# A change to a kernel

A Trainium2 kernel in raw Bass. Each change is traced through the code before it is run; then its result is given, and at the end why.

## The inputs

From the reference program:

~~~python
kernel_name = 'mk_seq_preln_d1_jaxref_r4_6a69b6'
~~~

The reference program's inputs, by name, type and shape:

~~~text
L0_attn_x: float32 [2, 1024, 512]
L0_attn_w_qkv: float32 [512, 1536]
L0_attn_w_out: float32 [512, 512]
L0_attn_decay_param: float32 [16]
L0_ffn_gate_w: float32 [512, 8]
L0_ffn_w_gate: float32 [8, 512, 352]
L0_ffn_w_up: float32 [8, 512, 352]
L0_ffn_w_down: float32 [8, 352, 512]
L0_ffn_sw_gate: float32 [512, 704]
L0_ffn_sw_up: float32 [512, 704]
L0_ffn_sw_down: float32 [704, 512]
~~~

## The kernel

This version passes the check below. Parts that the changes do not touch are left out, as marked.

~~~python
from contextlib import ExitStack
import concourse.bass as bass
from concourse import mybir
P = 128
F32 = mybir.dt.float32
F32R = mybir.dt.float32r
I32 = mybir.dt.int32
U32 = mybir.dt.uint32
ALU = mybir.AluOpType
ACT = mybir.ActivationFunctionType
AX_X = mybir.AxisListType.X
LN_EPS = 1e-5
DEN_EPS = 1e-6
def preln_decay_attention_moe(nc, x, w_qkv, w_out, decay, gate_w, w_gate, w_up, w_down,
                              sw_gate, sw_up, sw_down, out):
    B, S, D = x.shape
    T = B * S
    HEADS = decay.shape[0]
    DH = D // HEADS
    E, _, F = w_gate.shape
    KC = D // P
    NT = T // P
    BLK = 512
    TPB = BLK // P
    NB = T // BLK
    BPS = S // BLK
    HALVES = sw_gate.shape[1] // F
    assert HALVES == 2 and NT % 4 == 0 and D == BLK
    FROWS = [min(P, F - P * c) for c in range((F + P - 1) // P)]
    FC = len(FROWS)
    TOPK = 2
    JOBS = (TOPK * T - E) // P + E
    JOBS -= 1 if (TOPK * T + E * (P - 1)) // P < JOBS else 0
    JW = JOBS + JOBS % 2
# ... lines 35 to 37 left out
    with ExitStack() as ctx:
        def sb(name, shape, dt=F32, stack=ctx):
            return stack.enter_context(nc.sbuf_tensor(name, shape, dt))
        def psum(name, shape, dt=F32, stack=ctx):
            return stack.enter_context(nc.psum_tensor(name, shape, dt))
        def sem(name):
            return ctx.enter_context(nc.semaphore(name))
        ident = sb("ident", [P, P])
        gw = sb("gw", [P, KC, E])
        logits = sb("logits", [P, NT, E])
# ... lines 48 to 69 left out
        xn = asb("xn", [P, D])
# ... lines 71 to 84 left out
        at_l = asb("at_l", [P, KC, BLK], F32R)
        x2 = asb("x2", [P, 2, D])
        xn2 = asb("xn2", [P, 2, D])
        xn2T = asb("xn2T", [P, KC, P])
# ... lines 89 to 94 stand in the diff
        x_job = msb("x_job", [P, 2, D])
        xT = msb("xT", [P, 2, KC, P])
        silu = msb("silu", [P, 2, F])
# ... lines 98 to 113 stand in the diff
        row_b = msb("row_b", [P, NT])
        tab_a = msb("tab_a", [P, NT, E])
        score = msb("score", [P, NT, E])
        top = msb("top", [P, NT, 8])
        top_i = msb("top_i", [P, NT, 8], U32)
        top_f = msb("top_f", [P, TOPK, NT])
        pick = msb("pick", [P, TOPK, NT, E])
        picked = msb("picked", [P, NT, E])
        count = msb("count", [P, E, NT])
        upto = msb("upto", [P, E, NT])
        base = msb("base", [P, E, NT])
        slot_e = msb("slot_e", [P, NT, E])
        jobs_f = msb("jobs_f", [P, E])
        jobs_i = msb("jobs_i", [P, E], I32)
        jobs_end = msb("jobs_end", [P, E])
        jobs_beg = msb("jobs_beg", [P, E])
        slot_f = msb("slot_f", [P, TOPK, NT])
        slot_i = msb("slot_i", [P, TOPK * NT], I32)
        slot_ji = msb("slot_ji", [P, TOPK * NT], I32)
        slot_pi = msb("slot_pi", [P, TOPK * NT], I32)
        slot_j = msb("slot_j", [P, TOPK * NT])
        slot_p = msb("slot_p", [P, TOPK * NT])
        hot_p = msb("hot_p", [P, 2, P])
        hot_j = msb("hot_j", [P, 2, 2, JW])
        past = msb("past", [P, JW, E])
        job_ef = msb("job_ef", [P, JW])
        job_e = msb("job_e", [P, JW], I32)
        job_tok1 = msb("job_tok1", [P, JW])
        job_pad = msb("job_pad", [P, JW])
        job_tok = msb("job_tok", [P, JW], I32)
        job_w = msb("job_w", [P, JW])
        idx_in = msb("idx_in", [P, 2], I32)
# ... lines 146 to 148 left out
        turn = psum("turn", [P, KC, P], stack=pa)
        RING = 5
        ring = [psum(f"ring{i}", [P, BLK], stack=pa) for i in range(RING)]
        ps_den = psum("ps_den", [P, BLK], stack=pa)
        ps_gate = psum("ps_gate", [P, NT, 4 * E], stack=pa)
        pa.close()
        pm = ExitStack()
# ... lines 156 to 177 stand in the diff
        v_item = lambda n, c: items[(n, c, "v")]
        release = []
        def bank(eng, freed_by, value):
            m = len(release)
# ... lines 182 to 190 left out
        def _(pe):
            def split_product(ps, pairs):
# ... lines 193 to 195 left out
                for i, (a, b) in enumerate(steps):
                    ins = pe.matmul(ps, a, b, start=(i == 0), stop=(i == len(steps) - 1))
                return ins
# ... lines 199 to 202 left out
            def turn_x1(t):
# ... lines 204 to 206 left out
                for k in chunks:
                    ins = pe.transpose(turn[:, k, :], xn[:, k * P:(k + 1) * P], ident[:, :])
                ins.then_inc(s["turned1"], 1)
            def project(n, c, z):
# ... lines 211 to 213 left out
                ps = bank(pe, freed, i + 1)
                pairs = []
                for k in chunks:
                    cols = slice(z * D + c * P, z * D + (c + 1) * P)
                    pairs.append(((wq_h[:, k, cols], wq_l[:, k, cols]), (xnT_h[:, n % 2, k, :], xnT_l[:, n % 2, k, :])))
                split_product(ps[:, :], pairs).then_inc(s[name + "_mm"], 1)
# ... lines 220 to 226 left out
            def expand(n):
                pe.wait_ge(s["rden_s"], n + 1)
                for c in chunks:
                    items[(n, c, "ex")] = len(release)
                    ps = bank(pe, "a_s", n * KC + c + 1)
                    pe.matmul(ps[:, :], of_head[:, c, :], rden[:, :], start=True, stop=True).then_inc(s["ex_mm"], 1)
            def output(n, j):
# ... lines 234 to 237 left out
                ps = bank(pe, "x2_s", n * TPB + j + 1)
                tok = slice(j * P, (j + 1) * P)
                split_product(ps[:, :], [((at_h[:, k, tok], at_l[:, k, tok]), (wo_h[:, k, :], wo_l[:, k, :]))
                                         for k in chunks]).then_inc(s["out_mm"], 1)
            def turn_x2(t):
# ... lines 243 to 245 left out
                for k in chunks:
                    ins = pe.transpose(turn[:, k, :], xn2[:, t % 2, k * P:(k + 1) * P], ident[:, :])
                ins.then_inc(s["turned2"], 1)
            def gate(t):
# ... lines 250 to 252 left out
                for k in chunks:
                    ins = pe.matmul(ps_gate[:, t, 0:E], xn2T[:, k, :], gw[:, k, :], start=(k == 0),
                                    stop=(k == KC - 1))
                ins.then_inc(s["gate_mm"], 1)
# ... lines 257 to 311 left out
            gate((NB - 1) * TPB - 1)
            expand(NB - 1)
            for j in range(TPB):
                output(NB - 1, j)
# ... lines 316 to 339 stand in the diff
                    pe.wait_ge(s["hidT_s"], u)
# ... lines 341 to 418 stand in the diff
                if t >= 2:
                    sp.wait_ge(s["xn1"], t - 1)
                sp.dma_start(x_in[:, t % 2, :], xf[t * P:(t + 1) * P, :]).then_inc(s[f"xl{t % 2}"], 16)
            def load_res(t):
# ... lines 423 to 432 left out
            for k in chunks:
# ... lines 434 to 438 left out
            for c in chunks:
                if c == 0:
                    sp.wait_ge(s["w_lo"], KC)
                sp.dma_start(w_raw[:, 0:D], w_out[c * P:(c + 1) * P, :]).then_inc(s["w_out_in"], 16)
                sp.wait_ge(s["w_lo"], KC + c + 1)
            sp.dma_start(gw[:, :, :], gate_w.rearrange("(k p) e -> p k e", p=P)).then_inc(s["gw_in"], 16)
# ... lines 445 to 457 left out
            shared = [(sg[:, :, :], sw_gate.rearrange("(k p) f -> p k f", p=P)),
                      (su[:, :, :], sw_up.rearrange("(k p) f -> p k f", p=P))]
            for h in range(HALVES):
                r0 = h * F
                full = (FC - 1) * P
                shared += [(sd[:, h, 0:FC - 1, :], sw_down[r0:r0 + full, :].rearrange("(c p) d -> p c d", p=P)),
                           (sd[0:FROWS[-1], h, FC - 1, :], sw_down[r0 + full:r0 + F, :])]
            def load_job_x(t):
                if t >= 2:
                    sp.wait_ge(s["turned_x"], t - 1)
                sp.dma_start(x_job[:, t % 2, :], xn2_d[t * P:(t + 1) * P, :]).then_inc(s[f"xin{t % 2}"], 16)
            load_job_x(0)
            load_job_x(1)
            for dst, src in shared:
                sp.dma_start(dst, src).then_inc(s["shared_in"], 16)
            for e in range(E):
                full = (FC - 1) * P
                sp.dma_start(wg[:, e], w_gate[e].rearrange("(k p) f -> p k f", p=P)).then_inc(s["routed_in"], 16)
                sp.dma_start(wu[:, e], w_up[e].rearrange("(k p) f -> p k f", p=P)).then_inc(s["routed_in"], 16)
                sp.dma_start(wd[:, e, 0:FC - 1, :], w_down[e, 0:full, :].rearrange("(c p) d -> p c d", p=P))\
                  .then_inc(s["routed_in"], 16)
                sp.dma_start(wd[0:FROWS[-1], e, FC - 1, :], w_down[e, full:F, :]).then_inc(s["routed_in"], 16)
            for t in range(2, NT):
# ... lines 481 to 488 stand in the diff
            def const(ins):
                step[0] += 1
                ins.then_inc(s["cst_a"], 1)
                pool.wait_ge(s["cst_a"], step[0])
            def band(ap, pattern, base, mult):
                const(pool.affine_select(out=ap, in_=ap, compare_op=ALU.is_ge, fill=0.0, base=base,
                                         pattern=pattern, channel_multiplier=mult))
            for g in range(P // DH):
                pool.dma_start(dec[g * DH:(g + 1) * DH, :], bass.AP(decay.tensor, g, [[0, DH], [P // DH, KC]]),
                               allow_slow_non_contiguous=True).then_inc(s["dec_in"], 16)
            const(pool.memset(ident[:, :], 0.0))
            const(pool.affine_select(out=ident[:, :], in_=ident[:, :], compare_op=ALU.not_equal, fill=1.0,
                                     base=0, pattern=[[-1, P]], channel_multiplier=1))
            const(pool.memset(neg_half[:, :], -0.5))
            pool.nop().then_inc(s["consts"], 1)
            def rstd_of(mv, ve, rs, gate, value, got, done):
                pool.wait_ge(s[gate], value)
                pool.tensor_scalar(ve, mv, LN_EPS, None, ALU.add).then_inc(s[got], 1)
# ... lines 507 to 517 left out
            for ap, pat in ((head_of, [[P, KC], [-DH, HEADS]]),):
                const(pool.memset(ap[:, :, :], 1.0))
                band(ap[:, :, :], pat, 0, 1)
                band(ap[:, :, :], [[-a, b] for a, b in pat], DH - 1, -1)
            const(pool.memset(of_head[:, :, :], 1.0))
# ... lines 523 to 537 left out
            const(pool.memset(zeros[:, :], 0.0))
            for ap in (out, xn2_d):
                for a in range(8):
                    pool.dma_start(ap[T:ROWS, a * (D // 8):(a + 1) * (D // 8)], zeros[:, :])\
                        .then_inc(s["pad_out"], 16)
            const(pool.memset(ones[:, :], 1.0))
            const(pool.memset(tri[:, :], 1.0))
            band(tri[:, :], [[1, P]], -1, -1)
# ... lines 546 to 554 stand in the diff
                return s[f"yo{(t - 1) % 2}"], 16 * ((t - 1) // 2 + 1)
            def add_shared(t):
                pool.wait_ge(s["y_s"], t + 1)
                pool.dma_start(out[t * P:(t + 1) * P, :], y_job[:, t % 2, :], accum_op=ALU.add)\
                    .then_inc(s[f"yo{t % 2}"], 16)
            def gather(r, b):
                pool.tensor_copy(idx_in[:, b:b + 1], job_tok[:, bass.ds(r, 1)]).then_inc(s["idxg_s"], 1)
                seen, free = pool.to_reg(r + 1), pool.to_reg(NT + r - 1)
                pool.wait_ge(s["xn2_out0"], 8 * NT)
                pool.wait_ge(s["idxg_s"], seen)
                pool.wait_ge(s["turned_x"], free)
                pool.indirect_dma_start(x_job[:, b, :], None, xn2_d[:, :],
                                        bass.IndirectOffsetOnAxis(idx_in[:, b:b + 1], 0))\
                    .then_inc(s[f"gin{b}"], 16)
            def scatter(r, b):
                pool.wait_ge(s[f"yo{1 - b}"], 16 * (NT // 2) + 8 * (r + b))
                pool.tensor_copy(idx_out[:, b:b + 1], job_tok[:, bass.ds(r, 1)]).then_inc(s["idxs_s"], 1)
                seen, ready = pool.to_reg(r + 1), pool.to_reg(NT + r + 1)
                pool.wait_ge(s["x2_out0"], 8 * NT)
                pool.wait_ge(s["idxs_s"], seen)
# ... lines 575 to 597 stand in the diff
            act.activation(dec[:, :], dec[:, :], ACT.Exp, scale=-1.0).then_inc(s["dec_e"], 1)
            def hi_x(t):
                act.wait_ge(s["turned1"], t + 1)
                if t >= 2 * TPB:
                    act.wait_ge(s["q_mm"], KC * (t // TPB - 1))
                n, j = t // TPB, t % TPB
                act.copy(xnT_h[:, n % 2, :, j * P:(j + 1) * P], turn[:, :, :]).then_inc(s["hi1"], 1)
            def hi_w(k):
                if k < KC:
                    act.wait_ge(s["w_in"], 16 * (k + 1))
                    act.copy(wq_h[:, k, :], w_raw[:, :]).then_inc(s["w_hi"], 1)
                else:
                    act.wait_ge(s["w_out_in"], 16 * (k - KC + 1))
                    act.copy(wo_h[:, k - KC, :], w_raw[:, 0:D]).then_inc(s["w_hi"], 1)
# ... lines 612 to 621 left out
            def hi_a(n, c):
# ... lines 623 to 626 left out
                act.copy(at_h[:, c, :], num[:, n % 2, c, :]).then_inc(s["ah_s"], 1)
            def move_xn2T(t):
# ... lines 629 to 631 left out
                act.copy(xn2T[:, :, :], turn[:, :, :]).then_inc(s["xn2T_s"], 1)
# ... lines 633 to 642 left out
            for n in blocks:
# ... lines 644 to 653 left out
                if n:
                    for c in chunks:
# ... lines 656 to 668 left out
            for c in chunks:
                hi_a(NB - 1, c)
            for t in range((NB - 1) * TPB, NT):
                move_xn2T(t)
            def move_xT(t, b):
# ... lines 674 to 680 stand in the diff
            def move_y(t, b, first=False):
# ... lines 682 to 711 stand in the diff
            def link(ins):
                loc[0] += 1
                ins.then_inc(s["d_route"], 1)
                dve.wait_ge(s["d_route"], loc[0])
            dve.wait_ge(s["dec_e"], 1)
            dve.tensor_scalar(dec[:, :], dec[:, :], 1.0, None, ALU.add).then_inc(s["dec_1"], 1)
            dve.wait_ge(s["dec_1"], 1)
            dve.reciprocal(dec[:, :], dec[:, :]).then_inc(s["dec_ok"], 1)
# ... lines 720 to 727 left out
            def norm_x(t):
# ... lines 729 to 733 left out
                dve.tensor_scalar(xn[:, :], x_in[:, b, :], mean_var[:, b, 0:1], rstd[:, b:b + 1],
                                  ALU.subtract, ALU.mult).then_inc(s["xn1"], 1)
            def lo_x(t):
                n, j = t // TPB, t % TPB
                at = (slice(None), n % 2, slice(None), slice(j * P, (j + 1) * P))
# ... lines 739 to 741 left out
            def lo_w(k):
# ... lines 743 to 746 left out
                else:
                    dve.tensor_tensor(wo_l[:, k - KC, :], w_raw[:, 0:D], wo_h[:, k - KC, :].bitcast(F32),
                                      ALU.subtract).then_inc(s["w_lo"], 1)
            def states(n, c):
# ... lines 751 to 757 left out
                dve.scalar_tensor_tensor(out=phi_k[:, :], in0=exp_z[:, 0, :], scalar=1.0, in1=relu_z[:, 0, :],
                                         op0=ALU.min, op1=ALU.add).then_inc(s["phik_s"], 1)
# ... lines 760 to 766 left out
                dve.tensor_tensor_scan(run_k[:, :], dcol, phi_k[:, :], 0.0 if start else carry[:, 0, c:c + 1],
                                       ALU.mult, ALU.add).then_inc(s["sk_s"], 1)
                dve.wait_ge(s["kv_s"], i + 1)
                dve.tensor_tensor_scan(run_kv[:, :], dcol, kv[:, :], 0.0 if start else carry[:, 1, c:c + 1],
                                       ALU.mult, ALU.add).then_inc(s["skv_s"], 1)
# ... lines 772 to 906 left out
            norm_2(NT - 1)
            dve.wait_ge(s["gate_mm"], NT)
            dve.tensor_copy(logits[:, :, :], ps_gate[:, :, 0:E]).then_inc(s["logit_s"], 1)
# ... lines 910 to 989 stand in the diff
            def weigh_y(r, b):
# ... lines 991 to 1021 stand in the diff
        'L0_ffn_w_up', 'L0_ffn_w_down', 'L0_ffn_sw_gate', 'L0_ffn_sw_up', 'L0_ffn_sw_down']
def kernel(**inputs):
    import numpy as _np
# ... lines 1025 to 1033 left out
    B, S, D = inputs['L0_attn_x'].shape
    args.append(nc.dram_tensor("out_dram", (B * S + 128, D), _mybir.dt.float32, kind="ExternalOutput").ap())
    preln_decay_attention_moe(nc, *args)
    r = _run(nc, [arrays], core_ids=[0])
    return r.results[0]["out_dram"][:B * S].reshape(B, S, D)
~~~

## The check

Each version is built for the chip and then run in the instruction-level simulator with its race detector on. The run must end, and the outputs must be finite and agree with the reference within bounds. A version can fail by a data race, a semaphore race, a deadlock, NaN or inf, wrong values, a read of memory that it has not written, or a refusal by the build. The simulator fills memory that was never written with NaN and refuses most reads of bytes that still belong to an earlier tile.

## Change 1, to the kernel above

~~~diff
--- before.py
+++ after.py
@@ -89,6 +89,9 @@
         attn.close()
         moe = ExitStack()
         msb = lambda name, shape, dt=F32: sb(name, shape, dt, moe)
+        sg = msb("sg", [P, KC, HALVES * F])
+        su = msb("su", [P, KC, HALVES * F])
+        sd = msb("sd", [P, HALVES, FC, D])
         wg = msb("wg", [P, E, KC, F])
         wu = msb("wu", [P, E, KC, F])
         wd = msb("wd", [P, E, FC, D])
@@ -98,16 +101,14 @@
         hid = msb("hid", [P, 2, F])
         hidT = msb("hidT", [P, 2, FC, P])
         y_job = msb("y_job", [P, 2, D])
-        sg = msb("sg", [P, KC, HALVES * F])
-        su = msb("su", [P, KC, HALVES * F])
-        sd = msb("sd", [P, HALVES, FC, D])
         tri = msb("tri", [P, P])
         ones = msb("ones", [P, P])
         zeros = msb("zeros", [P, D // 8])
         iota_e = msb("iota_e", [P, E])
         iota_j = msb("iota_j", [P, JW])
         iota_p = msb("iota_p", [P, P])
-        token_1 = msb("token_1", [P, NT])
+        token_1 = msb("token_1", [P, TOPK, NT])
+        choice_w = msb("choice_w", [P, TOPK, NT])
         spare = msb("spare", [P, 1])
         not_first = msb("not_first", [P, E, NT])
         row_a = msb("row_a", [P, NT])
@@ -156,22 +157,26 @@
         turn_x = psum("turn_x", [P, KC, P], stack=pm)
         turn_h = psum("turn_h", [P, 4, P], stack=pm)
         ps_g = [psum(f"ps_g{i}", [P, 512], stack=pm) for i in range(2)]
-        ps_y = [psum(f"ps_y{i}", [P, D], stack=pm) for i in range(2)]
         ps_u = [psum(f"ps_u{i}", [P, 512], stack=pm) for i in range(2)]
+        ps_y = psum("ps_y", [P, D], stack=pm)
+        ps_rt = psum("ps_rt", [P, 512], stack=pm)
         pm.close()
         names = """w_in w_out_in w_hi w_lo consts dec_in dec_e dec_1 dec_ok gw_in xl0 xl1 stat1 var1 veps1 rstd1
             xn1 turned1 hi1 lo1 k_mm v_mm q_mm k_act q_act phik_s kv_s sk_s skv_s carry_s phiq_s qk_s num_s
             den_mm den_max rden_s ex_mm a_s ah_s al_s out_mm xr0 xr1 x2_s stat2 var2 veps2 rstd2_s xn2_s
             turned2 xn2T_s gate_mm logit_s x2_out0 x2_out1 xn2_out0 xn2_out1 pad_out cst_a cst_b
-            shared_in routed_in d_route rt_exp rt_exp_in rank_mm picked_s hot_s acc_mm tables_s
-            xin0 xin1 gin0 gin1 turned_x xT_s gu_mm silu_s hid_s turned_h hidT_s y_mm y_s idxg_s idxs_s yo0 yo1""".split()
+            shared_in routed_in d_route rt_exp rt_exp_in picked_s hot_s route_mm tables_s
+            xin0 xin1 gin0 gin1 turned_x xT_s g_mm u_mm silu_s hid_s turned_h hidT_s y_mm y_s idxg_s idxs_s yo0 yo1""".split()
         s = {n: sem(n) for n in names}
         block = ctx.enter_context(nc.Block())
         blocks = range(NB)
         chunks = range(KC)
-        ps_rank, ps_acc = ps_g[0], ps_g[1]
+        ps_rank, ps_acc = ps_rt[:, 0:2 * P], ps_rt[:, 2 * P:2 * P + 2 * JW]
         SHARED_DMAS = 2 + 2 * HALVES
         ROUTED_DMAS = 4 * E
+        FIRST_TABLE = 4
+        LAST_TABLE = FIRST_TABLE + TOPK * NT // 4 - 1
+        assert JOBS % 2 == 1 and FIRST_TABLE % 2 == 0 and LAST_TABLE % 2 == 1 and LAST_TABLE < NT - 3
         items = {}
         k_item = lambda n, c: items[(n, c, "k")]
         q_item = lambda n, c: items[(n, c, "q")]
@@ -316,24 +321,30 @@
             for t in range((NB - 1) * TPB, NT):
                 turn_x2(t)
                 gate(t)
-            def turn_job(t, b, first=False, routed=None):
-                if routed is None:
-                    pe.wait_ge(s[f"xin{b}"], 8 * (t - b) + 16)
-                else:
-                    pe.wait_ge(s[f"gin{b}"], 8 * (routed - b) + 16)
+            def turn_job(t, b, sem_in, n_in, first=False):
+                pe.wait_ge(s[f"{sem_in}{b}"], 8 * (n_in - b) + 16)
                 if not first:
                     pe.wait_ge(s["xT_s"], t)
                 for k in chunks:
                     ins = pe.transpose(turn_x[:, k, :], x_job[:, b, k * P:(k + 1) * P], ident[:, :])
                 ins.then_inc(s["turned_x"], 1)
-            def gate_up(u, b, t, tb, w_g, w_u, first=False):
+            def turn_tile(t, b, first=False):
+                turn_job(t, b, "xin", t, first)
+            def turn_gathered(r, b):
+                turn_job(NT + r, b, "gin", r)
+            def gate_product(u, b, t, tb, w, first=False):
                 pe.wait_ge(s["xT_s"], t + 1)
                 if not first:
+                    pe.wait_ge(s["silu_s"], u - 1)
+                for k in chunks:
+                    ins = pe.matmul(ps_g[b][:, 0:F], xT[:, tb, k, :], w(k), start=(k == 0), stop=(k == KC - 1))
+                ins.then_inc(s["g_mm"], 1)
+            def up_product(u, b, tb, w, first=False):
+                if not first:
                     pe.wait_ge(s["hid_s"], u - 1)
-                for ps, w in ((ps_g[b], w_g), (ps_u[b], w_u)):
-                    for k in chunks:
-                        ins = pe.matmul(ps[:, 0:F], xT[:, tb, k, :], w(k), start=(k == 0), stop=(k == KC - 1))
-                ins.then_inc(s["gu_mm"], 1)
+                for k in chunks:
+                    ins = pe.matmul(ps_u[b][:, 0:F], xT[:, tb, k, :], w(k), start=(k == 0), stop=(k == KC - 1))
+                ins.then_inc(s["u_mm"], 1)
             def turn_hidden(u, b, first=False):
                 pe.wait_ge(s["hid_s"], u + 1)
                 if not first:
@@ -341,78 +352,105 @@
                 for c, rows in enumerate(FROWS):
                     ins = pe.transpose(turn_h[0:rows, c, :], hid[:, b, c * P:c * P + rows], ident[:, :])
                 ins.then_inc(s["turned_h"], 1)
-            def down(u, b, t, tb, w_d, start, stop, first=False):
+            def down_product(u, b, t, w, start, stop, first=False):
                 pe.wait_ge(s["hidT_s"], u + 1)
                 if start and not first:
-                    pe.wait_ge(s["y_s"], t - 1)
+                    pe.wait_ge(s["y_s"], t)
                 for c, rows in enumerate(FROWS):
-                    ins = pe.matmul(ps_y[tb][:, :], hidT[0:rows, b, c, :], w_d(c, rows),
+                    ins = pe.matmul(ps_y[:, :], hidT[0:rows, b, c, :], w(c, rows),
                                     start=(start and c == 0), stop=(stop and c == FC - 1))
                 if stop:
                     ins.then_inc(s["y_mm"], 1)
-            def gate_up_shared(u, half, t, tb, first=False):
+            def shared_unit(half):
                 cols = slice(half * F, (half + 1) * F)
-                gate_up(u, half, t, tb, lambda k: sg[:, k, cols], lambda k: su[:, k, cols], first)
-            def down_shared(u, half, t, tb, first=False, first_y=False):
-                turn_hidden(u, half, first)
-                down(u, half, t, tb, lambda c, rows: sd[0:rows, half, c, :], half == 0, half == 1, first_y)
-            def gate_up_routed(r, b):
+                return lambda k: sg[:, k, cols], lambda k: su[:, k, cols]
+            def routed_unit(r):
                 e = pe.value_load(job_e[0:1, bass.ds(r, 1)], min_val=0, max_val=E - 1)
-                gate_up(HALVES * NT + r, b, NT + r, b, lambda k: wg[:, e, k, :], lambda k: wu[:, e, k, :])
-                return e
-            def down_routed(r, b):
-                e = pe.value_load(job_e[0:1, bass.ds(r, 1)], min_val=0, max_val=E - 1)
-                u = HALVES * NT + r
-                turn_hidden(u, b)
-                down(u, b, NT + r, b, lambda c, rows: wd[0:rows, e, c, :], True, True)
+                return lambda k: wg[:, e, k, :], lambda k: wu[:, e, k, :]
             def rank_tokens():
                 pe.wait_ge(s["picked_s"], 1)
-                pe.matmul(ps_rank[:, 0:P], tri[:, :], picked[:, :, :].rearrange("p t e -> p (t e)"),
-                          start=True, stop=True)
-                pe.matmul(ps_rank[:, P:2 * P], ones[:, :], picked[:, :, :].rearrange("p t e -> p (t e)"),
-                          start=True, stop=True).then_inc(s["rank_mm"], 1)
-            def slot_tables():
-                n = TOPK * NT
-                for m in range(n):
-                    pe.wait_ge(s["hot_s"], m + 1)
-                    pe.matmul(ps_acc[:, 0:2 * JW], hot_p[:, m % 2, :], hot_j[:, m % 2].rearrange("p a j -> p (a j)"),
-                              start=(m == 0), stop=(m == n - 1)).then_inc(s["acc_mm"], 1)
-            pe.wait_ge(s["logit_s"], 1)
-            turn_job(0, 0, True)
-            pe.wait_ge(s["cst_b"], 1)
-            rank_tokens()
-            slot_tables()
+                flat = picked[:, :, :].rearrange("p t e -> p (t e)")
+                pe.matmul(ps_rank[:, 0:P], tri[:, :], flat, start=True, stop=True).then_inc(s["route_mm"], 1)
+                pe.matmul(ps_rank[:, P:2 * P], ones[:, :], flat, start=True, stop=True).then_inc(s["route_mm"], 1)
+            def table_product(m, b, start=False, stop=False):
+                pe.wait_ge(s["hot_s"], m + 1)
+                pe.matmul(ps_acc[:, :], hot_p[:, b, :], hot_j[:, b].rearrange("p a j -> p (a j)"),
+                          start=start, stop=stop).then_inc(s["route_mm"], 1)
+            def tile_steps(t, b, routing, first=False, last=False):
+                u = 2 * t
+                gate_w, up_w = shared_unit(1)
+                gate_product(u + 1, 1, t, b, gate_w, first)
+                turn_hidden(u, 0, first)
+                up_product(u + 1, 1, b, up_w, first)
+                if last:
+                    turn_gathered(0, 1 - b)
+                else:
+                    turn_tile(t + 1, 1 - b)
+                down_product(u, 0, t, lambda c, rows: sd[0:rows, 0, c, :], True, False, first)
+                routing(0)
+                if last:
+                    gate_w, up_w = routed_unit(0)
+                else:
+                    gate_w, up_w = shared_unit(0)
+                gate_product(u + 2, 0, t + 1, 1 - b, gate_w)
+                turn_hidden(u + 1, 1)
+                up_product(u + 2, 0, 1 - b, up_w)
+                if last:
+                    turn_gathered(1, b)
+                down_product(u + 1, 1, t, lambda c, rows: sd[0:rows, 1, c, :], False, True)
+                routing(1)
+            no_routing = lambda half: None
+            turn_tile(0, 0, True)
             pe.wait_ge(s["shared_in"], 16 * SHARED_DMAS)
+            gate_w, up_w = shared_unit(0)
+            gate_product(0, 0, 0, 0, gate_w, True)
+            up_product(0, 0, 0, up_w, True)
+            tile_steps(0, 0, no_routing, first=True)
+            tile_steps(1, 1, lambda half: rank_tokens() if half == 0 else None)
+            tile_steps(2, 0, no_routing)
+            tile_steps(3, 1, no_routing)
+            def open_tables(half):
+                for j in range(2):
+                    table_product(2 * half + j, j, start=(half == 0 and j == 0))
+            def close_tables(half):
+                for j in range(2):
+                    m = TOPK * NT - 4 + 2 * half + j
+                    table_product(m, j, stop=(half == 1 and j == 1))
+            tile_steps(FIRST_TABLE, 0, open_tables)
+            tile_steps(FIRST_TABLE + 1, 1, lambda half: [table_product(4 + 2 * half + j, j) for j in range(2)])
+            with pe.Fori(FIRST_TABLE // 2 + 1, LAST_TABLE // 2) as i:
+                for b in range(2):
+                    t = 2 * i + b
+                    tile_steps(t, b, lambda half: [table_product(4 * (t - FIRST_TABLE) + 2 * half + j, j)
+                                                   for j in range(2)])
+            tile_steps(LAST_TABLE - 1, 0, lambda half: [table_product(TOPK * NT - 8 + 2 * half + j, j)
+                                                        for j in range(2)])
+            tile_steps(LAST_TABLE, 1, close_tables)
+            with pe.Fori((LAST_TABLE + 1) // 2, NT // 2 - 1) as i:
+                for b in range(2):
+                    tile_steps(2 * i + b, b, no_routing)
+            tile_steps(NT - 2, 0, no_routing)
+            pe.wait_ge(s["routed_in"], 16 * ROUTED_DMAS)
             pe.wait_ge(s["tables_s"], 1)
-            gate_up_shared(0, 0, 0, 0, True)
-            def two_tiles(i, first=False, last=False):
-                u, t = 4 * i, 2 * i
-                gate_up_shared(u + 1, 1, t, 0, first)
-                down_shared(u, 0, t, 0, first, first)
-                turn_job(t + 1, 1)
-                gate_up_shared(u + 2, 0, t + 1, 1)
-                down_shared(u + 1, 1, t, 0)
-                gate_up_shared(u + 3, 1, t + 1, 1)
-                down_shared(u + 2, 0, t + 1, 1, False, first)
-                if not last:
-                    turn_job(t + 2, 0)
-                    gate_up_shared(u + 4, 0, t + 2, 0)
-                    down_shared(u + 3, 1, t + 1, 1)
-            two_tiles(0, first=True)
-            with pe.Fori(1, NT // 2 - 1) as i:
-                two_tiles(i)
-            two_tiles(NT // 2 - 1, last=True)
-            pe.wait_ge(s["routed_in"], 16 * ROUTED_DMAS)
-            turn_job(NT, 0, routed=0)
-            gate_up_routed(0, 0)
-            down_shared(2 * NT - 1, 1, NT - 1, 1)
-            with pe.Fori(0, JOBS // 2) as i:
-                for b in range(2):
-                    r = 2 * i + b
-                    turn_job(NT + r + 1, 1 - b, routed=r + 1)
-                    gate_up_routed(r + 1, 1 - b)
-                    down_routed(r, b)
-            down_routed(JOBS - 1, 0)
+            tile_steps(NT - 1, 1, no_routing, last=True)
+            def job_step(r, b, ahead=2):
+                u = HALVES * NT + r
+                if ahead >= 1:
+                    gate_w, up_w = routed_unit(r + 1)
+                    gate_product(u + 1, 1 - b, NT + r + 1, 1 - b, gate_w)
+                turn_hidden(u, b)
+                if ahead >= 1:
+                    up_product(u + 1, 1 - b, 1 - b, up_w)
+                if ahead >= 2:
+                    turn_gathered(r + 2, b)
+                e = pe.value_load(job_e[0:1, bass.ds(r, 1)], min_val=0, max_val=E - 1)
+                down_product(u, b, NT + r, lambda c, rows: wd[0:rows, e, c, :], True, True)
+            with pe.Fori(0, (JOBS - 3) // 2) as i:
+                job_step(2 * i, 0)
+                job_step(2 * i + 1, 1)
+            job_step(JOBS - 3, 0)
+            job_step(JOBS - 2, 1, ahead=1)
+            job_step(JOBS - 1, 0, ahead=0)
         @block.sync
         def _(sp):
             def load_x(t):
@@ -481,8 +519,6 @@
                 load_job_x(t)
             for q in range(2):
                 sp.wait_ge(s[f"yo{q}"], 16 * ((NT + JOBS - 1 - q) // 2 + 1))
-        SHARED_DMAS = 2 + 2 * HALVES
-        ROUTED_DMAS = 4 * E
         @block.gpsimd
         def _(pool):
             step = [0]
@@ -546,9 +582,9 @@
             const(pool.memset(not_first[:, :, :], 1.0))
             const(pool.memset(not_first[:, :, 0:1], 0.0))
             for ap, pat, b0, mult in ((iota_e, [[1, E]], 0, 0), (iota_j, [[1, JW]], 0, 0),
-                                      (iota_p, [[1, P]], 0, 0), (token_1, [[P, NT]], 1, 1),
+                                      (iota_p, [[1, P]], 0, 0), (token_1, [[0, TOPK], [P, NT]], 1, 1),
                                       (spare, [[0, 1]], T + 1, 1)):
-                const(pool.iota(ap[:, :], pattern=pat, base=b0, channel_multiplier=mult,
+                const(pool.iota(ap[:], pattern=pat, base=b0, channel_multiplier=mult,
                                 allow_small_or_imprecise_dtypes=True))
             pool.nop().then_inc(s["cst_b"], 1)
             def prev_out(t):
@@ -575,23 +611,22 @@
                 pool.wait_ge(s["y_s"], ready)
                 pool.indirect_dma_start(out[:, :], bass.IndirectOffsetOnAxis(idx_out[:, b:b + 1], 0),
                                         y_job[:, b, :], None, compute_op=ALU.add).then_inc(s[f"yo{b}"], 16)
-            for t in range(NT - 2):
+            AHEAD = 4
+            for t in range(NT - AHEAD + 1):
                 add_shared(t)
             pool.wait_ge(s["tables_s"], 1)
             pool.wait_ge(s["pad_out"], 16 * 16)
-            gather(0, 0)
-            gather(1, 1)
-            add_shared(NT - 2)
-            add_shared(NT - 1)
-            with pool.Fori(0, JOBS // 2 - 1) as i:
+            for r in range(AHEAD):
+                gather(r, r % 2)
+                if r < AHEAD - 1:
+                    add_shared(NT - AHEAD + 1 + r)
+            with pool.Fori(0, (JOBS - AHEAD) // 2) as i:
                 for b in range(2):
-                    gather(2 * i + b + 2, b)
+                    gather(2 * i + b + AHEAD, b)
                     scatter(2 * i + b, b)
-            r = 2 * (JOBS // 2 - 1)
-            gather(r + 2, 0)
-            scatter(r, 0)
-            scatter(r + 1, 1)
-            scatter(r + 2, 0)
+            gather(JOBS - 1, 0)
+            for r in range(JOBS - AHEAD - 1, JOBS):
+                scatter(r, r % 2)
         @block.scalar
         def _(act):
             act.wait_ge(s["dec_in"], 16 * (P // DH))
@@ -674,7 +709,7 @@
                 act.wait_ge(s["turned_x"], t + 1)
                 act.copy(xT[:, b], turn_x[:, :, :]).then_inc(s["xT_s"], 1)
             def gate_silu(u, b, first=False):
-                act.wait_ge(s["gu_mm"], u + 1)
+                act.wait_ge(s["g_mm"], u + 1)
                 if not first:
                     act.wait_ge(s["hid_s"], u - 1)
                 act.activation(silu[:, b, :], ps_g[b][:, 0:F], ACT.Silu).then_inc(s["silu_s"], 1)
@@ -682,30 +717,34 @@
                 act.wait_ge(s["y_mm"], t + 1)
                 if not first:
                     act.wait_ge(s[f"yo{b}"], 8 * (t - b))
-                act.copy(y_job[:, b, :], ps_y[b][:, :]).then_inc(s["y_s"], 1)
+                act.copy(y_job[:, b, :], ps_y[:, :]).then_inc(s["y_s"], 1)
             act.wait_ge(s["gate_mm"], NT)
             stores_done(act)
             move_xT(0, 0)
             act.wait_ge(s["rt_exp_in"], 1)
             act.activation(tab_a[:, :, :], tab_a[:, :, :], ACT.Exp).then_inc(s["rt_exp"], 1)
-            def two_tiles(i, first=False):
-                u, t = 4 * i, 2 * i
-                gate_silu(u + 1, 1, first)
-                move_xT(t + 1, 1)
-                gate_silu(u + 2, 0)
-                move_y(t, 0, first)
-                gate_silu(u + 3, 1)
-                move_xT(t + 2, 0)
-                gate_silu(u + 4, 0)
-                move_y(t + 1, 1, first)
+            def tile_steps(t, b, first=False, first_y=False, last=False):
+                gate_silu(2 * t + 1, 1, first)
+                move_xT(t + 1, 1 - b)
+                gate_silu(2 * t + 2, 0)
+                if last:
+                    move_xT(t + 2, b)
+                move_y(t, b, first_y or first)
             gate_silu(0, 0, True)
-            two_tiles(0, first=True)
-            with act.Fori(1, NT // 2) as i:
-                two_tiles(i)
-            with act.Fori(0, JOBS // 2) as i:
-                for b in (1, 2):
-                    move_xT(NT + 2 * i + b, b % 2)
-                    gate_silu(HALVES * NT + 2 * i + b, b % 2)
+            tile_steps(0, 0, first=True)
+            tile_steps(1, 1, first_y=True)
+            with act.Fori(1, NT // 2 - 1) as i:
+                for b in range(2):
+                    tile_steps(2 * i + b, b)
+            tile_steps(NT - 2, 0)
+            tile_steps(NT - 1, 1, last=True)
+            with act.Fori(0, (JOBS - 3) // 2) as i:
+                for b in range(2):
+                    gate_silu(HALVES * NT + 2 * i + b + 1, 1 - b)
+                    move_xT(NT + 2 * i + b + 2, b)
+            gate_silu(HALVES * NT + JOBS - 2, 1)
+            move_xT(NT + JOBS - 1, 0)
+            gate_silu(HALVES * NT + JOBS - 1, 0)
         @block.vector
         def _(dve):
             loc = [0]
@@ -910,80 +949,90 @@
             stores_done(dve)
             dve.wait_ge(s["logit_s"], 1)
             wide = lambda ap: ap.unsqueeze(2).broadcast_to([P, NT, E])
-            link(dve.tensor_reduce(row_a[:, :], logits[:, :, :], AX_X, ALU.max))
-            dve.tensor_tensor(tab_a[:, :, :], logits[:, :, :], wide(row_a[:, :]), ALU.subtract)\
-                .then_inc(s["rt_exp_in"], 1)
-            dve.wait_ge(s["rt_exp"], 1)
-            link(dve.tensor_reduce(row_a[:, :], tab_a[:, :, :], AX_X, ALU.add))
-            link(dve.reciprocal(row_b[:, :], row_a[:, :]))
-            link(dve.tensor_tensor(score[:, :, :], tab_a[:, :, :], wide(row_b[:, :]), ALU.mult))
-            for t in range(NT):
-                ins = dve.max(top[:, t, :], score[:, t, :])
-            link(ins)
-            for t in range(NT):
-                ins = dve.max_index(top_i[:, t, :], top[:, t, :], score[:, t, :])
-            link(ins)
-            dve.wait_ge(s["cst_b"], 1)
-            link(dve.tensor_copy(top_f[:, :, :], top_i[:, :, 0:TOPK].rearrange("p t k -> p k t")))
-            over_t = iota_e[:, :].unsqueeze(1).broadcast_to([P, NT, E])
-            for k in range(TOPK):
-                ins = dve.tensor_tensor(pick[:, k], wide(top_f[:, k, :]), over_t, ALU.is_equal)
-            link(ins)
-            dve.tensor_tensor(picked[:, :, :], pick[:, 0], pick[:, 1], ALU.add).then_inc(s["picked_s"], 1)
-            dve.wait_ge(s["rank_mm"], 1)
-            ranks = ps_rank[:, 0:P].rearrange("p (t e) -> p t e", e=E)
-            totals = ps_rank[:, P:2 * P].rearrange("p (t e) -> p e t", e=E)
-            link(dve.tensor_copy(count[:, :, :], totals))
-            flat = lambda ap: ap.rearrange("p e t -> p (e t)")
-            link(dve.tensor_tensor_scan(flat(upto[:, :, :]), flat(not_first[:, :, :]), flat(count[:, :, :]), 0.0,
-                                        ALU.mult, ALU.add))
-            link(dve.tensor_scalar(jobs_i[:, :], upto[:, :, NT - 1], float(P - 1), None, ALU.add))
-            link(dve.tensor_scalar(jobs_i[:, :], jobs_i[:, :], 7, None, ALU.arith_shift_right))
-            link(dve.tensor_copy(jobs_f[:, :], jobs_i[:, :]))
-            link(dve.tensor_tensor_scan(jobs_end[:, :], ones[:, 0:E], jobs_f[:, :], 0.0, ALU.mult, ALU.add))
-            link(dve.tensor_tensor(jobs_beg[:, :], jobs_end[:, :], jobs_f[:, :], ALU.subtract))
-            link(dve.tensor_tensor(base[:, :, :], upto[:, :, :], count[:, :, :], ALU.subtract))
-            link(dve.tensor_scalar(jobs_beg[:, :], jobs_beg[:, :], float(P), None, ALU.mult))
-            link(dve.tensor_tensor(base[:, :, :], base[:, :, :],
-                                   jobs_beg[:, :].unsqueeze(2).broadcast_to([P, E, NT]), ALU.add))
-            link(dve.tensor_tensor(slot_e[:, :, :], ranks, base[:, :, :].rearrange("p e t -> p t e"), ALU.add))
-            for k in range(TOPK):
-                link(dve.tensor_tensor(tab_a[:, :, :], slot_e[:, :, :], pick[:, k], ALU.mult))
-                link(dve.tensor_reduce(slot_f[:, k, :], tab_a[:, :, :], AX_X, ALU.add))
-            link(dve.tensor_copy(slot_i[:, :], slot_f[:, :, :].rearrange("p k t -> p (k t)")))
-            link(dve.tensor_scalar(slot_ji[:, :], slot_i[:, :], 7, None, ALU.arith_shift_right))
-            link(dve.tensor_scalar(slot_pi[:, :], slot_i[:, :], P - 1, None, ALU.bitwise_and))
-            link(dve.tensor_copy(slot_j[:, :], slot_ji[:, :]))
-            link(dve.tensor_copy(slot_p[:, :], slot_pi[:, :]))
-            link(dve.tensor_tensor(past[:, :, :], iota_j[:, :].unsqueeze(2).broadcast_to([P, JW, E]),
-                                   jobs_end[:, :].unsqueeze(1).broadcast_to([P, JW, E]), ALU.is_ge))
-            link(dve.tensor_reduce(job_ef[:, :], past[:, :, :], AX_X, ALU.add))
-            link(dve.tensor_scalar(job_e[:, :], job_ef[:, :], float(E - 1), None, ALU.min))
-            for m in range(TOPK * NT):
-                k, t = m // NT, m % NT
-                if m >= 2:
-                    dve.wait_ge(s["acc_mm"], m - 1)
-                dve.tensor_scalar(hot_p[:, m % 2, :], iota_p[:, :], slot_p[:, m:m + 1], None, ALU.is_equal)
-                dve.tensor_scalar(hot_j[:, m % 2, 0, :], iota_j[:, :], slot_j[:, m:m + 1], token_1[:, t:t + 1],
+            def softmax_in():
+                link(dve.tensor_reduce(row_a[:, :], logits[:, :, :], AX_X, ALU.max))
+                dve.tensor_tensor(tab_a[:, :, :], logits[:, :, :], wide(row_a[:, :]), ALU.subtract)\
+                    .then_inc(s["rt_exp_in"], 1)
+            def softmax_out():
+                dve.wait_ge(s["rt_exp"], 1)
+                link(dve.tensor_reduce(row_a[:, :], tab_a[:, :, :], AX_X, ALU.add))
+                link(dve.reciprocal(row_b[:, :], row_a[:, :]))
+                link(dve.tensor_tensor(score[:, :, :], tab_a[:, :, :], wide(row_b[:, :]), ALU.mult))
+            def best_two():
+                for t in range(NT):
+                    ins = dve.max(top[:, t, :], score[:, t, :])
+                link(ins)
+            def best_experts():
+                for t in range(NT):
+                    ins = dve.max_index(top_i[:, t, :], top[:, t, :], score[:, t, :])
+                link(ins)
+            def picks():
+                dve.wait_ge(s["cst_b"], 1)
+                dve.tensor_copy(choice_w[:, :, :], top[:, :, 0:TOPK].rearrange("p t k -> p k t"))
+                link(dve.tensor_copy(top_f[:, :, :], top_i[:, :, 0:TOPK].rearrange("p t k -> p k t")))
+                over_t = iota_e[:, :].unsqueeze(1).broadcast_to([P, NT, E])
+                for k in range(TOPK):
+                    ins = dve.tensor_tensor(pick[:, k], wide(top_f[:, k, :]), over_t, ALU.is_equal)
+                link(ins)
+                dve.tensor_tensor(picked[:, :, :], pick[:, 0], pick[:, 1], ALU.add).then_inc(s["picked_s"], 1)
+            def first_slots():
+                dve.wait_ge(s["route_mm"], 2)
+                totals = ps_rank[:, P:2 * P].rearrange("p (t e) -> p e t", e=E)
+                link(dve.tensor_copy(count[:, :, :], totals))
+                flat = lambda ap: ap.rearrange("p e t -> p (e t)")
+                link(dve.tensor_tensor_scan(flat(upto[:, :, :]), flat(not_first[:, :, :]), flat(count[:, :, :]), 0.0,
+                                            ALU.mult, ALU.add))
+                link(dve.tensor_scalar(jobs_i[:, :], upto[:, :, NT - 1], float(P - 1), None, ALU.add))
+                link(dve.tensor_scalar(jobs_i[:, :], jobs_i[:, :], 7, None, ALU.arith_shift_right))
+                link(dve.tensor_copy(jobs_f[:, :], jobs_i[:, :]))
+                link(dve.tensor_tensor_scan(jobs_end[:, :], ones[:, 0:E], jobs_f[:, :], 0.0, ALU.mult, ALU.add))
+                link(dve.tensor_tensor(jobs_beg[:, :], jobs_end[:, :], jobs_f[:, :], ALU.subtract))
+                link(dve.tensor_tensor(base[:, :, :], upto[:, :, :], count[:, :, :], ALU.subtract))
+                link(dve.tensor_scalar(jobs_beg[:, :], jobs_beg[:, :], float(P), None, ALU.mult))
+                link(dve.tensor_tensor(base[:, :, :], base[:, :, :],
+                                       jobs_beg[:, :].unsqueeze(2).broadcast_to([P, E, NT]), ALU.add))
+            def slots():
+                ranks = ps_rank[:, 0:P].rearrange("p (t e) -> p t e", e=E)
+                link(dve.tensor_tensor(slot_e[:, :, :], ranks, base[:, :, :].rearrange("p e t -> p t e"), ALU.add))
+                for k in range(TOPK):
+                    link(dve.tensor_tensor(tab_a[:, :, :], slot_e[:, :, :], pick[:, k], ALU.mult))
+                    link(dve.tensor_reduce(slot_f[:, k, :], tab_a[:, :, :], AX_X, ALU.add))
+                link(dve.tensor_copy(slot_i[:, :], slot_f[:, :, :].rearrange("p k t -> p (k t)")))
+                link(dve.tensor_scalar(slot_ji[:, :], slot_i[:, :], 7, None, ALU.arith_shift_right))
+                link(dve.tensor_scalar(slot_pi[:, :], slot_i[:, :], P - 1, None, ALU.bitwise_and))
+                link(dve.tensor_copy(slot_j[:, :], slot_ji[:, :]))
+                link(dve.tensor_copy(slot_p[:, :], slot_pi[:, :]))
+            def job_experts():
+                link(dve.tensor_tensor(past[:, :, :], iota_j[:, :].unsqueeze(2).broadcast_to([P, JW, E]),
+                                       jobs_end[:, :].unsqueeze(1).broadcast_to([P, JW, E]), ALU.is_ge))
+                link(dve.tensor_reduce(job_ef[:, :], past[:, :, :], AX_X, ALU.add))
+                link(dve.tensor_scalar(job_e[:, :], job_ef[:, :], float(E - 1), None, ALU.min))
+            token_m = token_1[:, :, :].rearrange("p k t -> p (k t)")
+            weight_m = choice_w[:, :, :].rearrange("p k t -> p (k t)")
+            def one_hots(m, b):
+                at = bass.ds(m, 1)
+                dve.wait_ge(s["route_mm"], m + 1)
+                dve.tensor_scalar(hot_p[:, b, :], iota_p[:, :], slot_p[:, at], None, ALU.is_equal)
+                dve.tensor_scalar(hot_j[:, b, 0, :], iota_j[:, :], slot_j[:, at], token_m[:, at],
                                   ALU.is_equal, ALU.mult)
-                dve.tensor_scalar(hot_j[:, m % 2, 1, :], iota_j[:, :], slot_j[:, m:m + 1], top[:, t, k:k + 1],
+                dve.tensor_scalar(hot_j[:, b, 1, :], iota_j[:, :], slot_j[:, at], weight_m[:, at],
                                   ALU.is_equal, ALU.mult).then_inc(s["hot_s"], 1)
-            dve.wait_ge(s["acc_mm"], TOPK * NT)
-            link(dve.tensor_copy(job_tok1[:, :], ps_acc[:, 0:JW]))
-            link(dve.tensor_copy(job_w[:, :], ps_acc[:, JW:2 * JW]))
-            link(dve.tensor_scalar(job_pad[:, :], job_tok1[:, :], 0.0, spare[:, 0:1], ALU.is_equal, ALU.mult))
-            dve.scalar_tensor_tensor(out=job_tok[:, :], in0=job_tok1[:, :], scalar=-1.0, in1=job_pad[:, :],
-                                     op0=ALU.add, op1=ALU.add).then_inc(s["tables_s"], 1)
-            dve.wait_ge(s["tables_s"], 1)
+            def tables():
+                dve.wait_ge(s["route_mm"], 2 + TOPK * NT)
+                link(dve.tensor_copy(job_tok1[:, :], ps_acc[:, 0:JW]))
+                link(dve.tensor_copy(job_w[:, :], ps_acc[:, JW:2 * JW]))
+                link(dve.tensor_scalar(job_pad[:, :], job_tok1[:, :], 0.0, spare[:, 0:1], ALU.is_equal, ALU.mult))
+                dve.scalar_tensor_tensor(out=job_tok[:, :], in0=job_tok1[:, :], scalar=-1.0, in1=job_pad[:, :],
+                                         op0=ALU.add, op1=ALU.add).then_inc(s["tables_s"], 1)
+                dve.wait_ge(s["tables_s"], 1)
             def hidden(u, b, first=False):
                 dve.wait_ge(s["silu_s"], u + 1)
+                dve.wait_ge(s["u_mm"], u + 1)
                 if not first:
                     dve.wait_ge(s["turned_h"], u - 1)
                 dve.tensor_tensor(hid[:, b, :], ps_u[b][:, 0:F], silu[:, b, :], ALU.mult).then_inc(s["hid_s"], 1)
             def move_hidT(u, b):
                 dve.wait_ge(s["turned_h"], u + 1)
-                for c, rows in enumerate(FROWS):
-                    pass
                 dve.tensor_copy(hidT[:, b, 0:FC - 1, :], turn_h[:, 0:FC - 1, :])
                 dve.tensor_copy(hidT[0:FROWS[-1], b, FC - 1, :], turn_h[0:FROWS[-1], FC - 1, :])\
                     .then_inc(s["hidT_s"], 1)
@@ -991,31 +1040,33 @@
                 t = NT + r
                 dve.wait_ge(s["y_mm"], t + 1)
                 dve.wait_ge(s[f"yo{b}"], 8 * (t - b))
-                dve.tensor_scalar(y_job[:, b, :], ps_y[b][:, :], job_w[:, bass.ds(r, 1)], None, ALU.mult)\
+                dve.tensor_scalar(y_job[:, b, :], ps_y[:, :], job_w[:, bass.ds(r, 1)], None, ALU.mult)\
                     .then_inc(s["y_s"], 1)
-            def four(u, first=False):
-                hidden(u + 1, 1, first)
-                move_hidT(u, 0)
-                hidden(u + 2, 0)
-                move_hidT(u + 1, 1)
-                hidden(u + 3, 1)
-                move_hidT(u + 2, 0)
+            def unit_step(u, b, first=False):
+                move_hidT(u, b)
+                hidden(u + 1, 1 - b, first)
+            def tile_steps(t, routing, first=False):
+                for half in range(HALVES):
+                    unit_step(2 * t + half, half, first and half == 0)
+                    routing(half)
+            softmax_in()
+            softmax_out()
+            best_two()
             hidden(0, 0, True)
-            four(0, True)
-            with dve.Fori(1, NT // 2) as i:
-                hidden(4 * i, 0)
-                move_hidT(4 * i - 1, 1)
-                four(4 * i)
+            tile_steps(0, lambda half: best_experts() if half == 0 else picks(), first=True)
+            tile_steps(1, lambda half: first_slots() if half == 1 else None)
+            tile_steps(2, lambda half: slots() if half == 0 else job_experts())
+            tile_steps(3, lambda half: None)
+            with dve.Fori(FIRST_TABLE, LAST_TABLE + 1) as t:
+                tile_steps(t, lambda half: [one_hots(4 * t - 4 * FIRST_TABLE + 2 * half + j, j) for j in range(2)])
+            tile_steps(LAST_TABLE + 1, lambda half: tables() if half == 0 else None)
+            with dve.Fori(LAST_TABLE + 2, NT) as t:
+                tile_steps(t, lambda half: None)
             R0 = HALVES * NT
-            hidden(R0, 0)
-            move_hidT(R0 - 1, 1)
             with dve.Fori(0, JOBS // 2) as i:
-                hidden(R0 + 2 * i + 1, 1)
-                move_hidT(R0 + 2 * i, 0)
-                weigh_y(2 * i, 0)
-                hidden(R0 + 2 * i + 2, 0)
-                move_hidT(R0 + 2 * i + 1, 1)
-                weigh_y(2 * i + 1, 1)
+                for b in range(2):
+                    unit_step(R0 + 2 * i + b, b)
+                    weigh_y(2 * i + b, b)
             move_hidT(R0 + JOBS - 1, 0)
             weigh_y(JOBS - 1, 0)
 _INS = ['L0_attn_x', 'L0_attn_w_qkv', 'L0_attn_w_out', 'L0_attn_decay_param', 'L0_ffn_gate_w', 'L0_ffn_w_gate',
~~~

### Trace

1. Hunks in order.
- `sg`, `su`, `sd` move to the head of the `moe` stack.
- `token_1` becomes `[P, TOPK, NT]`; `choice_w` is new.
- PSUM: one `ps_y`, new `ps_rt` holding `ps_rank` and `ps_acc`; semaphores `route_mm`, `g_mm`, `u_mm`; `FIRST_TABLE`, `LAST_TABLE`.
- PE: gate and up split, routing woven into tiles, waits on `logit_s` and `cst_b` removed, `job_step` turns two jobs ahead.
- Duplicate `SHARED_DMAS`, `ROUTED_DMAS` removed.
- Pool: 3-D iota; `AHEAD = 4` reorders `gather`, `add_shared`, `scatter`; touches `idx_in`, `x_job`.
- ACT: new order, `g_mm`, single `ps_y`.
- DVE: routing in pieces, `one_hots` at register offsets, `u_mm` wait.

2. Sizes. `picked` flattened fills `[:, 0:P]`, so NT·E = 128; with `L0_ffn_gate_w` [512, 8], E = 8, NT = 16, T = 2048. JOBS = 4088//128 + 8 = 39, and 5112//128 = 39 leaves it; JW = 40. LAST_TABLE = 11: odd and below 13, so the assert holds.

3. PSUM. `turn_x`, `turn_h`, two `ps_g`, two `ps_u`, `ps_y`, `ps_rt` make 8 banks; `ps_rt` uses 256 + 80 = 336 of 512 columns. In allocation order it lies over `ps_gate` (lines 146 to 148 are left out). Does the lost `logit_s` wait expose that bank? Its first write, `rank_tokens`, waits `picked_s` ≥ 1, which DVE raises after its own waits on `logit_s` and `cst_b`. Both removed waits are covered.

4. Shared bank of `ps_rank` and `ps_acc`. The Trainium skill, "PSUM — Partial Sum Buffer", states that a first matmul clears the written-bits of the whole bank, not the data, and that two engines in one bank collide. Both rank matmuls are single groups. DVE reads totals after `route_mm` ≥ 2 and ranks in `slots()` (tile 2), linked, before `one_hots(0)` raises `hot_s`. `table_product(0)` has the only later `start`. PE covers m = 0..3 (tile 4), 4..7 (tile 5), 8..23 (`Fori(3, 5)`), 24..27, 28..31. `tables()` waits 34 = 2 + 32. The accumulation is intact.

5. `hot_p`, `hot_j` reuse. `one_hots(m)` waits `route_mm` ≥ m+1; product m−2 brings the count to 2 + (m−1) = m+1. At m = 31 the wait is 32, product 29. `choice_w` is written in `picks()` from the linked `top`, tiles before its first read; `token_m` and `weight_m` share the `(k t)` order of `slot_j`, and both scalars are fp32. `weigh_y` already uses `bass.ds` on a DVE scalar; on builder limits for two such scalars the Trainium skill does not say.

6. Single `ps_y`. `down_product` with `start` waits `y_s` ≥ t, the evacuation of tile t−1: t = 1 needs `move_y(0)`, t = 16 needs `move_y(15)`, t = 54 needs `weigh_y(37)`. This also orders the last ACT increment of `y_s` before the first DVE one.

7. Unit buffers. `gate_product` waits `silu_s` ≥ u−1 and `up_product` waits `hid_s` ≥ u−1, the readers of unit u−2. `hidden` waits both `silu_s` and `u_mm` ≥ u+1. `move_xT(17, 1)` follows `turn_gathered(1, 1)`, issued after `up_product(31)`, the last reader of `xT[:, 1]`; the Trainium skill, "TensorE: Matmul & The Clock Gate", states that matmuls end in program order. Counts agree: ACT loop of 18 trips gives silu 33..68 and xT 18..53, then 69, 54, 70; PE step 36 turns job 38, t = 54.

8. Cycles? Pool runs `add_shared(0..12)`, gather 0, add 13, gather 1, add 14, gather 2, add 15, gather 3. `turn_gathered(0)` in tile 15 needs add 12 (`y_s` ≥ 13) and `turned_x` ≥ 15. `turn_gathered(1)` needs add 13 (`y_s` ≥ 14); `move_y(15)` needs `yo1` ≥ 112, also add 13. The loop of 17 trips gives gathers 4..37 and scatters 0..33, then gather 38 and scatters 34..38. Gather r+4 needs the turn of job r+2, done in step r; `weigh_y(r+2)` needs scatter r, next on Pool. Every wait has an earlier producer.

9. `x_job` and `gin`. The DMA of `gather(r)` follows `turned_x` ≥ NT+r−1: r = 0 gives 15, tile 14 turned; r = 2 gives 17, job 0 turned. One DMA per `gin{b}` is in flight at a time.

10. `idx_in`. `gather` opens with `pool.tensor_copy(idx_in[:, b:b + 1], ...)`, before any wait; the `turned_x` wait stands after the copy. The DMA of `gather(r−2)` reads that same column through `IndirectOffsetOnAxis(idx_in[:, b:b + 1], 0)`. Is it complete when the copy runs?
- Before the change: the copy of gather 2 followed `add_shared(15)`, `y_s` ≥ 16. PE issued `turn_job(NT, 0, routed=0)`, with its `gin0` ≥ 16 wait, ahead of the last `down_shared`, so gather 0 had ended. In the loop, scatter r−1 waited `y_s` ≥ NT+r, which came after the turn of job r.
- After the change: the copy of gather 2 follows `turned_x` ≥ 16 (gather 1: tile 15 turned, inside PE tile 14) and `y_s` ≥ 15 (`move_y(14)`, after `y_mm` 15 at the end of tile 14). The `gin0` ≥ 16 wait lies in PE tile 15, later than both producers. No wait seen by Pool descends from it.
- Gather 3: `turned_x` ≥ 17 and `y_s` ≥ 16. `move_y(15)` follows `move_xT(17)`, hence `gin1` ≥ 16. That one is ordered.
- Gather 4: its copy follows `turned_x` ≥ 18 (job 1) and `y_s` ≥ 16; gather 2 ends at `gin0` ≥ 32, awaited for turn 19. Unordered.
- Middle, gather 14: seen are `turned_x` ≥ 28 (job 11), `y_s` ≥ 26 (job 9, whose down follows the turn of job 11) and `yo0` ≥ 208 (scatter 8).
The Trainium skill, "DMA: Bandwidth & Descriptors", gives the completion semaphore as the ordering a kernel has for a DMA; at which moment the indices are read, it does not say. The write to `idx_in[:, 0]` has no semaphore path from the DMA that reads it.

11. Remaining places. `idx_out`: scatter r waits `yo{1-b}` for scatter r−1, which itself waited for r−2, all before the copy. Scatter 0 waits `yo1` ≥ 128, add 15. `SHARED_DMAS` stays defined above. `gate_w` becomes a local of the PE function; the printed PE lines use `gw`. SBUF grows by 192 bytes of data; `tri` keeps its offset, and the waits that guard reuse of attention space are left out.

12. Weighing. PSUM sharing, counts and cycles close on printed lines. The one open fault is the write-after-read on `idx_in[:, 0:1]` between the indirect DMA of gather 0 and the copy of gather 2, lacking an ordering path on every schedule and repeated at gather 4. A build refusal over register operands is possible but unsupported by the printed lines. The forecast is a data race reported at gather 2.

Verdict before the run: it fails with a data race (chance of passing: 27 in 100).

### Result

The version failed with a data race.

~~~text
RaceCondition: Single-core race (core 0)
WRITE(idx_in) without proper synchronization with prior op READ(idx_in) that updates gin0 to 16, but this WRITE only waited on gin0 >= 0.
Prior Instruction I-2991 :  PL DMACopy out=[dt.float32@x_job_set:[[1024, 128], [1, 512]]] in=[dt.float32@xn2_scratch_set:[[512, 2176], [1, 512]], dt.int32@idx_in_set:[[2, 128], [1, 1]], R[Pool_last_index_2989]] queue=qPoolDynamic mode=Copy oob_is_err=True cce_op=AluOpType.bypass single_packet=False ant_dge_precooked=False  update:S[gin0]+=16
Current Instruction I-3007 :  PL TensorCopy out=[dt.int32@idx_in_set:[[2, 128], [1, 1]]] in=[dt.int32@job_tok_set+2:[[40, 128], [1, 1]]]  update:S[idxg_s]++1
~~~

## Trying a fix

Step 10 of the trace found this fault. I-2991 is the DMA of `gather(0, 0)`, which raises `gin0` to 16; I-3007 reads `job_tok_set+2`, so it is the copy of `gather(2, 0)`, made with `gin0` >= 0. The copy needs its own wait on `gin{b}`; `idx_out` is already covered.

~~~diff
--- before.py
+++ after.py
@@ -595,4 +595,5 @@
                     .then_inc(s[f"yo{t % 2}"], 16)
             def gather(r, b):
+                pool.wait_ge(s[f"gin{b}"], 8 * (r - b))
                 pool.tensor_copy(idx_in[:, b:b + 1], job_tok[:, bass.ds(r, 1)]).then_inc(s["idxg_s"], 1)
                 seen, free = pool.to_reg(r + 1), pool.to_reg(NT + r - 1)
~~~

Before gather r, `gin{b}` has had (r - b)/2 increments of 16, so `8 * (r - b)` demands exactly the earlier ones: 0 for gathers 0 and 1, 16 for 2, 304 for 38. Each awaited DMA is already issued on Pool, so no cycle arises. `scatter` and `weigh_y` use the same form of expression. Left are a wait for zero, one more register value in the loop and a fault that the first one hid; a pass is likely. Chance of passing: 81 in 100.

The patched version passed the check.

The run confirms that this one wait removes the reported race and that no further fault hid behind it in this check; the patched version was not run on a chip. The patch cures the fault: the DMA of gather r already stood behind the turn of job r−2, hence behind that gather's end, so only the overlap of the copy with the earlier DMA is given up, and the four gathers ahead stay. The waits for zero were accepted.

## Why change 1 failed

An engine instruction that rewrites an operand of a DMA has to be ordered after that DMA's completion; awaiting the DMA's full completion count, on a path that reaches that write, gives that order. This rule comes from the message and from the Trainium skill, "DMA: Bandwidth & Descriptors".

Before the change the copy followed `add_shared(NT - 1)`, and PE had awaited gather 0 before the last `down_shared`. Harm on a chip is unsettled.

The trace in hindsight. Step 10 decided it: it named the pair that the message reports and the chain of waits that had protected it before. Its claim that gather 4 is unordered holds on recount but was not run apart; the added wait covers it. Step 11 rested on left-out guards of attention space; the strides and row count in the message agree with JW = 40 and T = 2048. The build accepted the register-offset scalars doubted in steps 5 and 12. The trace named no second fault, and the patched version showed none.

To carry over. When a DMA is moved further ahead in a pipeline, check that each engine write refilling one of its operands, an index column included, follows the full completion count of the previous DMA that used those bytes. A wait placed after the copy, or a chain through other engines that held at the old depth, has to be recounted at the new depth.
